# Later transposes of the later field pairs in each group, gathers started before the first weight splits, and deferred loading of the MLP constants

A Trainium2 kernel in raw Bass, reviewed for correctness before it was run.

## The reference

~~~python
import numpy as np
import jax
import jax.numpy as jnp
def _softmax(x, axis=-1):
    return jax.nn.softmax(x, axis=axis)
def _gelu(x):
    return jax.nn.gelu(x, approximate=True)
def _silu(x):
    return jax.nn.silu(x)
def _sigmoid(x):
    return jax.nn.sigmoid(x)
def _layernorm(x, axis=-1, eps=1e-05):
    m = jnp.mean(x, axis=axis, keepdims=True)
    v = jnp.var(x, axis=axis, keepdims=True)
    return (x - m) / jnp.sqrt(v + eps)
def _scatter_add(tgt, idx, src, axis=0):
    return tgt.at[idx].add(src)
def _segment_sum(src, seg, n):
    return jax.ops.segment_sum(src, seg, n)
kernel_name = 'mk_dlrm_tower_d1_rec_r8_325c94'
def setup_inputs(seed: int=0):
    np.random.seed(seed)
    _w = jnp.asarray
    def _rec_inputs():
        import jax
        import jax.numpy as jnp
        _tk = jax.random.key(seed)
        dense_ctx = jax.random.normal(jax.random.fold_in(_tk, 190), (2048, 16), jnp.float32)
        ids = jnp.stack([jax.random.randint(jax.random.fold_in(_tk, 200 + f), (2048,), 0, v, jnp.int32) for f, v in enumerate([12500, 1250, 1250, 125000, 1250, 12500, 125000, 1000, 1000, 125000, 12500, 1250, 12500, 1250, 1000, 1250, 1250, 1250, 1250, 1250, 1000, 1000, 1250, 1000, 1250, 12500, 12500, 1250, 1250, 12500, 1250, 1000, 1000, 1000, 1000, 1250, 1250, 1000, 1000, 1250])], axis=1)
        tbl_0 = 0.05 * jax.random.normal(jax.random.fold_in(_tk, 500 + 0), (12500, 64), jnp.float32)
        tbl_1 = 0.05 * jax.random.normal(jax.random.fold_in(_tk, 500 + 1), (1250, 64), jnp.float32)
        tbl_2 = 0.05 * jax.random.normal(jax.random.fold_in(_tk, 500 + 2), (1250, 64), jnp.float32)
        tbl_3 = 0.05 * jax.random.normal(jax.random.fold_in(_tk, 500 + 3), (125000, 64), jnp.float32)
        tbl_4 = 0.05 * jax.random.normal(jax.random.fold_in(_tk, 500 + 4), (1250, 64), jnp.float32)
        tbl_5 = 0.05 * jax.random.normal(jax.random.fold_in(_tk, 500 + 5), (12500, 64), jnp.float32)
        tbl_6 = 0.05 * jax.random.normal(jax.random.fold_in(_tk, 500 + 6), (125000, 64), jnp.float32)
        tbl_7 = 0.05 * jax.random.normal(jax.random.fold_in(_tk, 500 + 7), (1000, 64), jnp.float32)
        tbl_8 = 0.05 * jax.random.normal(jax.random.fold_in(_tk, 500 + 8), (1000, 64), jnp.float32)
        tbl_9 = 0.05 * jax.random.normal(jax.random.fold_in(_tk, 500 + 9), (125000, 64), jnp.float32)
        tbl_10 = 0.05 * jax.random.normal(jax.random.fold_in(_tk, 500 + 10), (12500, 64), jnp.float32)
        tbl_11 = 0.05 * jax.random.normal(jax.random.fold_in(_tk, 500 + 11), (1250, 64), jnp.float32)
        tbl_12 = 0.05 * jax.random.normal(jax.random.fold_in(_tk, 500 + 12), (12500, 64), jnp.float32)
        tbl_13 = 0.05 * jax.random.normal(jax.random.fold_in(_tk, 500 + 13), (1250, 64), jnp.float32)
        tbl_14 = 0.05 * jax.random.normal(jax.random.fold_in(_tk, 500 + 14), (1000, 64), jnp.float32)
        tbl_15 = 0.05 * jax.random.normal(jax.random.fold_in(_tk, 500 + 15), (1250, 64), jnp.float32)
        tbl_16 = 0.05 * jax.random.normal(jax.random.fold_in(_tk, 500 + 16), (1250, 64), jnp.float32)
        tbl_17 = 0.05 * jax.random.normal(jax.random.fold_in(_tk, 500 + 17), (1250, 64), jnp.float32)
        tbl_18 = 0.05 * jax.random.normal(jax.random.fold_in(_tk, 500 + 18), (1250, 64), jnp.float32)
        tbl_19 = 0.05 * jax.random.normal(jax.random.fold_in(_tk, 500 + 19), (1250, 64), jnp.float32)
        tbl_20 = 0.05 * jax.random.normal(jax.random.fold_in(_tk, 500 + 20), (1000, 64), jnp.float32)
        tbl_21 = 0.05 * jax.random.normal(jax.random.fold_in(_tk, 500 + 21), (1000, 64), jnp.float32)
        tbl_22 = 0.05 * jax.random.normal(jax.random.fold_in(_tk, 500 + 22), (1250, 64), jnp.float32)
        tbl_23 = 0.05 * jax.random.normal(jax.random.fold_in(_tk, 500 + 23), (1000, 64), jnp.float32)
        tbl_24 = 0.05 * jax.random.normal(jax.random.fold_in(_tk, 500 + 24), (1250, 64), jnp.float32)
        tbl_25 = 0.05 * jax.random.normal(jax.random.fold_in(_tk, 500 + 25), (12500, 64), jnp.float32)
        tbl_26 = 0.05 * jax.random.normal(jax.random.fold_in(_tk, 500 + 26), (12500, 64), jnp.float32)
        tbl_27 = 0.05 * jax.random.normal(jax.random.fold_in(_tk, 500 + 27), (1250, 64), jnp.float32)
        tbl_28 = 0.05 * jax.random.normal(jax.random.fold_in(_tk, 500 + 28), (1250, 64), jnp.float32)
        tbl_29 = 0.05 * jax.random.normal(jax.random.fold_in(_tk, 500 + 29), (12500, 64), jnp.float32)
        tbl_30 = 0.05 * jax.random.normal(jax.random.fold_in(_tk, 500 + 30), (1250, 64), jnp.float32)
        tbl_31 = 0.05 * jax.random.normal(jax.random.fold_in(_tk, 500 + 31), (1000, 64), jnp.float32)
        tbl_32 = 0.05 * jax.random.normal(jax.random.fold_in(_tk, 500 + 32), (1000, 64), jnp.float32)
        tbl_33 = 0.05 * jax.random.normal(jax.random.fold_in(_tk, 500 + 33), (1000, 64), jnp.float32)
        tbl_34 = 0.05 * jax.random.normal(jax.random.fold_in(_tk, 500 + 34), (1000, 64), jnp.float32)
        tbl_35 = 0.05 * jax.random.normal(jax.random.fold_in(_tk, 500 + 35), (1250, 64), jnp.float32)
        tbl_36 = 0.05 * jax.random.normal(jax.random.fold_in(_tk, 500 + 36), (1250, 64), jnp.float32)
        tbl_37 = 0.05 * jax.random.normal(jax.random.fold_in(_tk, 500 + 37), (1000, 64), jnp.float32)
        tbl_38 = 0.05 * jax.random.normal(jax.random.fold_in(_tk, 500 + 38), (1000, 64), jnp.float32)
        tbl_39 = 0.05 * jax.random.normal(jax.random.fold_in(_tk, 500 + 39), (1250, 64), jnp.float32)
        _rk = jax.random.fold_in(_tk, 7)
        W_top1 = 0.0354441 * jax.random.normal(jax.random.fold_in(_tk, 801), (796, 512), jnp.float32)
        W_top2 = 0.0441942 * jax.random.normal(jax.random.fold_in(_tk, 802), (512, 256), jnp.float32)
        W_top3 = 0.0625 * jax.random.normal(jax.random.fold_in(_tk, 803), (256, 1), jnp.float32)
        b_top1 = jnp.zeros((512,), jnp.float32)
        b_top2 = jnp.zeros((256,), jnp.float32)
        return (dense_ctx, ids, tbl_0, tbl_1, tbl_2, tbl_3, tbl_4, tbl_5, tbl_6, tbl_7, tbl_8, tbl_9, tbl_10, tbl_11, tbl_12, tbl_13, tbl_14, tbl_15, tbl_16, tbl_17, tbl_18, tbl_19, tbl_20, tbl_21, tbl_22, tbl_23, tbl_24, tbl_25, tbl_26, tbl_27, tbl_28, tbl_29, tbl_30, tbl_31, tbl_32, tbl_33, tbl_34, tbl_35, tbl_36, tbl_37, tbl_38, tbl_39, W_top1, b_top1, W_top2, b_top2, W_top3)
    dense_ctx, ids, tbl_0, tbl_1, tbl_2, tbl_3, tbl_4, tbl_5, tbl_6, tbl_7, tbl_8, tbl_9, tbl_10, tbl_11, tbl_12, tbl_13, tbl_14, tbl_15, tbl_16, tbl_17, tbl_18, tbl_19, tbl_20, tbl_21, tbl_22, tbl_23, tbl_24, tbl_25, tbl_26, tbl_27, tbl_28, tbl_29, tbl_30, tbl_31, tbl_32, tbl_33, tbl_34, tbl_35, tbl_36, tbl_37, tbl_38, tbl_39, W_top1, b_top1, W_top2, b_top2, W_top3 = _rec_inputs()
    def _L0_rec_setup():
        import jax, jax.numpy as jnp
        import numpy as np
        def _pair_indices(num_fields):
            i_idx, j_idx = np.triu_indices(num_fields, k=1)
            return (jnp.asarray(i_idx), jnp.asarray(j_idx))
        key = jax.random.key(seed)
        k1, k2 = jax.random.split(key)
        B, F, D = (256, 40, 64)
        P = F * (F - 1) // 2
        x = jax.random.normal(k1, (B, F, D), dtype=jnp.float32)
        W = jax.random.normal(k2, (P, D, D), dtype=jnp.float32) * (1.0 / np.sqrt(D))
        return {'x': x, 'W': W}
    _L0_rec_all = _L0_rec_setup()
    _L0_rec_in = {k: v for k, v in _L0_rec_all.items() if k in ('W',)}
    del _L0_rec_all
    return {'dense_ctx': dense_ctx, 'ids': ids, 'tbl_0': tbl_0, 'tbl_1': tbl_1, 'tbl_2': tbl_2, 'tbl_3': tbl_3, 'tbl_4': tbl_4, 'tbl_5': tbl_5, 'tbl_6': tbl_6, 'tbl_7': tbl_7, 'tbl_8': tbl_8, 'tbl_9': tbl_9, 'tbl_10': tbl_10, 'tbl_11': tbl_11, 'tbl_12': tbl_12, 'tbl_13': tbl_13, 'tbl_14': tbl_14, 'tbl_15': tbl_15, 'tbl_16': tbl_16, 'tbl_17': tbl_17, 'tbl_18': tbl_18, 'tbl_19': tbl_19, 'tbl_20': tbl_20, 'tbl_21': tbl_21, 'tbl_22': tbl_22, 'tbl_23': tbl_23, 'tbl_24': tbl_24, 'tbl_25': tbl_25, 'tbl_26': tbl_26, 'tbl_27': tbl_27, 'tbl_28': tbl_28, 'tbl_29': tbl_29, 'tbl_30': tbl_30, 'tbl_31': tbl_31, 'tbl_32': tbl_32, 'tbl_33': tbl_33, 'tbl_34': tbl_34, 'tbl_35': tbl_35, 'tbl_36': tbl_36, 'tbl_37': tbl_37, 'tbl_38': tbl_38, 'tbl_39': tbl_39, 'W_top1': W_top1, 'b_top1': b_top1, 'W_top2': W_top2, 'b_top2': b_top2, 'W_top3': W_top3, 'L0_rec_W': _L0_rec_in['W']}
def reference(dense_ctx, ids, tbl_0, tbl_1, tbl_2, tbl_3, tbl_4, tbl_5, tbl_6, tbl_7, tbl_8, tbl_9, tbl_10, tbl_11, tbl_12, tbl_13, tbl_14, tbl_15, tbl_16, tbl_17, tbl_18, tbl_19, tbl_20, tbl_21, tbl_22, tbl_23, tbl_24, tbl_25, tbl_26, tbl_27, tbl_28, tbl_29, tbl_30, tbl_31, tbl_32, tbl_33, tbl_34, tbl_35, tbl_36, tbl_37, tbl_38, tbl_39, W_top1, b_top1, W_top2, b_top2, W_top3, L0_rec_W):
    import jax
    import jax.numpy as jnp
    def _L0_rec_ref(x, W):
        import jax, jax.numpy as jnp
        import numpy as np
        def _pair_indices(num_fields):
            i_idx, j_idx = np.triu_indices(num_fields, k=1)
            return (jnp.asarray(i_idx), jnp.asarray(j_idx))
        B, F, D = x.shape
        i_idx, j_idx = _pair_indices(F)
        vi = x[:, i_idx, :]
        vj = x[:, j_idx, :]
        viW = jnp.einsum('bpd,pde->bpe', vi, W)
        out = jnp.einsum('bpe,bpe->bp', viW, vj)
        return out
    e = jnp.stack([tbl_0[ids[:, 0]], tbl_1[ids[:, 1]], tbl_2[ids[:, 2]], tbl_3[ids[:, 3]], tbl_4[ids[:, 4]], tbl_5[ids[:, 5]], tbl_6[ids[:, 6]], tbl_7[ids[:, 7]], tbl_8[ids[:, 8]], tbl_9[ids[:, 9]], tbl_10[ids[:, 10]], tbl_11[ids[:, 11]], tbl_12[ids[:, 12]], tbl_13[ids[:, 13]], tbl_14[ids[:, 14]], tbl_15[ids[:, 15]], tbl_16[ids[:, 16]], tbl_17[ids[:, 17]], tbl_18[ids[:, 18]], tbl_19[ids[:, 19]], tbl_20[ids[:, 20]], tbl_21[ids[:, 21]], tbl_22[ids[:, 22]], tbl_23[ids[:, 23]], tbl_24[ids[:, 24]], tbl_25[ids[:, 25]], tbl_26[ids[:, 26]], tbl_27[ids[:, 27]], tbl_28[ids[:, 28]], tbl_29[ids[:, 29]], tbl_30[ids[:, 30]], tbl_31[ids[:, 31]], tbl_32[ids[:, 32]], tbl_33[ids[:, 33]], tbl_34[ids[:, 34]], tbl_35[ids[:, 35]], tbl_36[ids[:, 36]], tbl_37[ids[:, 37]], tbl_38[ids[:, 38]], tbl_39[ids[:, 39]]], axis=1)
    z = _L0_rec_ref(e, L0_rec_W)
    z = z.reshape(z.shape[0], -1)
    h = jnp.concatenate([z, dense_ctx], axis=1)
    h = jnp.maximum(h @ W_top1 + b_top1, 0.0)
    h = jnp.maximum(h @ W_top2 + b_top2, 0.0)
    y = h @ W_top3
    return y
_drawn_inputs = setup_inputs
def setup_inputs(seed=0):
    import zlib
    import numpy as np
    out = dict(_drawn_inputs(seed))
    spreads = {'b_top1': (0.0, 0.1), 'b_top2': (0.0, 0.1)}
    factors = {}
    for name, (base, spread) in spreads.items():
        noise = np.random.default_rng([zlib.crc32(name.encode()), seed]).standard_normal(out[name].shape)
        drawn = base * np.exp(spread * noise) if base else spread * noise
        out[name] = jnp.asarray(drawn.astype(out[name].dtype))
    for name, factor in factors.items():
        out[name] = (out[name] * factor).astype(out[name].dtype)
    return out
~~~

## The kernel before

This version passed the check below.

~~~python
import concourse.bass as bass
import concourse.mybir as mybir
import numpy as np
from contextlib import ExitStack
B, F, D, DENSE = 2048, 40, 64, 16
N1, N2 = 512, 256
P128 = 128
GROUPS = 2
GB = B // GROUPS
HALF = 512
CHUNKS = GB // HALF
TILES = GB // P128
PAIRS = F // 2
def block_list():
    out = []
    for k in reversed(range(PAIRS)):
        for i in (2 * k + 1, 2 * k):
            out += [(i, jp) for jp in range(PAIRS - 1, k, -1)]
        out.append((2 * k, k))
    return out
BLOCKS = block_list()
NB = len(BLOCKS)
QUADS = NB // 4
ZQ = 16
ZT = -(-QUADS // ZQ)
DENSE_ROW = 16
W_COLS = 2 * D
LOAD_BLOCKS = 8
FIELDS = F - 1
START = {}
for _n, (_i, _jp) in enumerate(BLOCKS):
    START.setdefault(_i, _n)
COUNT = {i: sum(1 for a, _ in BLOCKS if a == i) for i in START}
def z_place(n, half):
    q, strip = n // 4, n % 4
    return 32 * strip + 2 * (q % ZQ) + half, q // ZQ
U_SLOTS, P_SLOTS, WF_SLOTS, WQ_SLOTS = 3, 8, 2, 3
MLP_STEPS = N1 // P128 + N2 // P128 + 1
def tr_at(r):
    return (r - 1) ** 2 if r >= 2 else -6 + 2 * r
def pe_order():
    steps = []
    for g in range(GROUPS):
        for r in range(PAIRS):
            at = tr_at(r)
            steps.append((g * NB + at - 0.5, ("tr", g, r)))
        for n in range(NB):
            steps.append((g * NB + n, ("main", g, n)))
        for q in range(QUADS):
            at = g * NB + 4 * q + 5.2
            steps.append((min(at, g * NB + NB - 0.6), ("red", g, q)))
        for m in range(MLP_STEPS):
            steps.append((g * NB + NB - 0.55 + 0.001 * m, ("mlp", g, m)))
    return [s for _, s in sorted(steps, key=lambda x: x[0])]
PE_STEPS = pe_order()
U_USES = [s for s in PE_STEPS if s[0] != "red"]
U_AT = {s: k for k, s in enumerate(U_USES)}
def field_seq(g, f):
    return g * FIELDS + (FIELDS - 1 - f)
def hi_key(g, f):
    if f >= FIELDS - 2 and (g or f == FIELDS - 1):
        return g * NB - 0.57 + 0.001 * (FIELDS - 1 - f)
    return g * NB + START[f + 1] + min(0.5 * COUNT[f + 1], 3.0) + 0.1
def act_order():
    steps = []
    for g in range(GROUPS):
        for r in range(PAIRS):
            at = tr_at(r)
            steps.append((g * NB + at - 0.4, ("v", g, r)))
        for f in range(FIELDS):
            steps.append((hi_key(g, f), ("hi", g, f)))
        for q in range(QUADS):
            first = g == 0 and q < WQ_SLOTS
            steps.append((-20 + q if first else g * NB + 4 * q - 8, ("wh", g, q)))
        for t in range(ZT):
            q = min(ZQ * (t + 1), QUADS) - 1
            steps.append((min(g * NB + 4 * q + 5.5, g * NB + NB - 0.58), ("z", g, t)))
        for m in range(MLP_STEPS):
            steps.append((g * NB + NB - 0.55 + 0.001 * m, ("mlp", g, m)))
    return [s for _, s in sorted(steps, key=lambda x: x[0])]
def dve_order():
    steps = []
    for g in range(GROUPS):
        for n in range(NB):
            steps.append((g * NB + n, ("mul", g, n)))
        for f in range(FIELDS):
            steps.append((max(hi_key(g, f) + 0.05, g * NB - 0.01) - 0.00001 * f, ("lo", g, f)))
    return [s for _, s in sorted(steps, key=lambda x: x[0])]
def sp_order():
    steps = []
    for g in range(GROUPS):
        for r in range(PAIRS):
            before = tr_at(r - 1) if r else -8
            steps.append((g * NB + max(before + 0.3, tr_at(r) - 8), ("nat", g, r)))
        for f in range(FIELDS):
            if f >= FIELDS - 2:
                at = g * NB + tr_at(PAIRS - 1 - f // 2) + 0.7 - 0.001 * f
            else:
                at = max(hi_key(g, f + 2) + 0.07, g * NB + 0.001, g * NB + tr_at(PAIRS - 1 - f // 2) - 0.3)
            steps.append((at - 0.00001 * f, ("dup", g, f)))
        for c in range(NB // LOAD_BLOCKS):
            at = g * NB + LOAD_BLOCKS * c - 19
            steps.append((min(at, -18) if g == 0 and c < 2 else at, ("w", g, c)))
    return [s for _, s in sorted(steps, key=lambda x: x[0])]
AHEAD, PACE = 2.5, 3.9
def pool_order():
    total = GROUPS * PAIRS * TILES * 2
    steps, done = [("wl", w) for w in range(WQ_SLOTS)], 0
    for w in range(WQ_SLOTS, GROUPS * QUADS):
        g, q = divmod(w, QUADS)
        pairs = min((4 * q + 3) ** 0.5 + AHEAD, PAIRS)
        need = min(total, max(int((g * PAIRS + pairs) * TILES * 2) + 4, int(PACE * w)))
        steps += [("gather", x) for x in range(done, need)]
        done = max(done, need)
        steps.append(("wl", w))
    return steps
STAGE_TILES = 4
UNIT = STAGE_TILES * 2
def build(nc, ids, tables, dense_t, w_blocks, w1, b1, w2, b2, w3, y):
    fp32, fp32r, i32 = mybir.dt.float32, mybir.dt.float32r, mybir.dt.int32
    ALU = mybir.AluOpType
    ACT = mybir.ActivationFunctionType
    emb = nc.dram_tensor("emb_scratch", [GROUPS, PAIRS, GB, P128], fp32, kind="Internal").ap()
    ctx = ExitStack()
    with ctx:
        def sb(name, shape, dt=fp32):
            return ctx.enter_context(nc.sbuf_tensor(name, shape, dt))
        def sem(name):
            return ctx.enter_context(nc.semaphore(name))
        V = sb("V", [P128, PAIRS, GB])
        dup = sb("dup", [P128, 2, GB])
        hl = sb("hl", [P128, 2, GB], fp32r)
        wf = sb("wf", [P128, WF_SLOTS, LOAD_BLOCKS * W_COLS])
        wh = sb("wh", [P128, WQ_SLOTS, 4 * W_COLS], fp32r)
        wl = sb("wl", [P128, WQ_SLOTS, 4 * W_COLS], fp32r)
        P = sb("P", [P128, P_SLOTS, GB])
        z = sb("z", [P128, ZT, GB])
        w1s = sb("w1s", [P128, ZT, N1])
        w2s = sb("w2s", [P128, N1 // P128, N2])
        w3s = sb("w3s", [P128, N2 // P128])
        b1s = sb("b1s", [P128, N1 // P128])
        b2s = sb("b2s", [P128, N2 // P128])
        stage = sb("stage", [P128, 2, STAGE_TILES, P128])
        nat = sb("nat", [P128, TILES, P128])
        idx = sb("idx", [P128, GROUPS * TILES, F], i32)
        ident = sb("ident", [P128, P128])
        sel = sb("sel", [P128, 62])
        Ups = ctx.enter_context(nc.psum_tensor("Ups", [P128, U_SLOTS, GB], fp32))
        Zps = ctx.enter_context(nc.psum_tensor("Zps", [P128, GB], fp32))
        consts_loaded = sem("consts_loaded")
        idx_loaded = sem("idx_loaded")
        ident_zeroed = sem("ident_zeroed")
        ident_ready = sem("ident_ready")
        sel_zeroed = sem("sel_zeroed")
        sel_ready = sem("sel_ready")
        gathered = [sem("gathered0"), sem("gathered1")]
        emb_written = [sem("emb_written0"), sem("emb_written1")]
        nat_loaded = sem("nat_loaded")
        dup_loaded = [sem("dup_loaded0"), sem("dup_loaded1")]
        wf_loaded = [sem("wf_loaded0"), sem("wf_loaded1")]
        dense_loaded = sem("dense_loaded")
        tr_done = sem("tr_done")
        main_done = sem("main_done")
        red_done = sem("red_done")
        mlp_done = sem("mlp_done")
        mul_done = sem("mul_done")
        lo_done = sem("lo_done")
        v_done = sem("v_done")
        hi_done = sem("hi_done")
        wh_done = sem("wh_done")
        z_done = sem("z_done")
        mlp_out = sem("mlp_out")
        wl_done = sem("wl_done")
        y_written = sem("y_written")
        block = ctx.enter_context(nc.Block())
        def wait(eng, s, value):
            if value > 0:
                eng.wait_ge(s, value)
        @block.sync
        def _(sp):
            sp.dma_start(idx[:, :, :], ids.rearrange("(t p) f -> p t f", p=P128)).then_inc(idx_loaded, 16)
            for dst, src in (
                (w1s[:, :, :], w1), (w2s[:, :, :], w2.rearrange("(k p) n -> p k n", p=P128)),
                (w3s[:, :], w3),
                (b1s[:, :], b1),
                (b2s[:, :], b2),
            ):
                sp.dma_start(dst, src).then_inc(consts_loaded, 16)
            for kind, g, x in sp_order():
                if kind == "w":
                    c = g * (NB // LOAD_BLOCKS) + x
                    wait(sp, wl_done, 2 * (c - 1))
                    wait(sp, wh_done, 2 * (c - 1))
                    for h in range(2):
                        sp.dma_start(wf[D * h:D * h + D, c % WF_SLOTS, :],
                                     w_blocks[:, x * LOAD_BLOCKS * W_COLS:(x + 1) * LOAD_BLOCKS * W_COLS]
                                     ).then_inc(wf_loaded[c % WF_SLOTS], 16)
                elif kind == "nat":
                    m = g * PAIRS + x
                    wait(sp, tr_done, m)
                    wait(sp, emb_written[0], 16 * (m + 1))
                    wait(sp, emb_written[1], 16 * (m + 1))
                    sp.dma_start(nat[:, :, :], emb[g, x].rearrange("(t p) c -> p t c", p=P128)
                                 ).then_inc(nat_loaded, 16)
                else:
                    s = field_seq(g, x)
                    wait(sp, lo_done, s - 1)
                    wait(sp, v_done, g * PAIRS + PAIRS - x // 2)
                    for h in range(2):
                        sp.dma_start(dup[D * h:D * h + D, s % 2, :],
                                     V[D * (x % 2):D * (x % 2) + D, x // 2, :]).then_inc(dup_loaded[s % 2], 16)
            sp.wait_ge(y_written, 16 * GROUPS)
        @block.gpsimd
        def _(pool):
            pool.memset(ident[:, :], 0.0).then_inc(ident_zeroed, 1)
            pool.wait_ge(ident_zeroed, 1)
            pool.affine_select(out=ident[:, :], in_=ident[:, :], compare_op=ALU.not_equal, fill=1.0, base=0,
                               pattern=[[-1, P128]], channel_multiplier=1).then_inc(ident_ready, 1)
            pool.wait_ge(idx_loaded, 16)
            n_units = GROUPS * PAIRS * 2
            def write_out(u):
                g, rest = divmod(u, PAIRS * 2)
                r, h = divmod(rest, 2)
                pool.wait_ge(gathered[u % 2], 16 * UNIT * (u // 2 + 1))
                rows = slice(h * STAGE_TILES * P128, (h + 1) * STAGE_TILES * P128)
                pool.dma_start(emb[g, r, rows, :].rearrange("(t p) c -> p t c", p=P128), stage[:, u % 2, :, :]
                               ).then_inc(emb_written[u % 2], 16)
            for kind, x in pool_order():
                if kind == "gather":
                    u, k = divmod(x, UNIT)
                    g, rest = divmod(u, PAIRS * 2)
                    r, h = divmod(rest, 2)
                    t, f = k // 2, k % 2
                    if k == 0 and u >= 2:
                        pool.wait_ge(emb_written[u % 2], 16 * (u // 2))
                    field = 2 * (PAIRS - 1 - r) + f
                    tile = g * TILES + h * STAGE_TILES + t
                    pool.indirect_dma_start(
                        out=stage[:, u % 2, t, D * f:D * f + D], out_offset=None, in_=tables[field][:, :],
                        in_offset=bass.IndirectOffsetOnAxis(ap=idx[:, tile, field:field + 1], axis=0),
                    ).then_inc(gathered[u % 2], 16)
                    if k == 3 and u >= 1:
                        write_out(u - 1)
                    if u == n_units - 1 and k == UNIT - 1:
                        write_out(u)
                else:
                    c = x // 2
                    pool.wait_ge(wf_loaded[c % WF_SLOTS], 32 * (c // WF_SLOTS + 1))
                    pool.wait_ge(wh_done, x + 1)
                    wait(pool, main_done, 4 * (x - WQ_SLOTS + 1))
                    half = slice((x % 2) * 4 * W_COLS, (x % 2 + 1) * 4 * W_COLS)
                    pool.tensor_tensor(wl[:, x % WQ_SLOTS, :], wf[:, c % WF_SLOTS, half], wh[:, x % WQ_SLOTS, :],
                                       ALU.subtract).then_inc(wl_done, 1)
        @block.scalar
        def _(act):
            act.wait_ge(consts_loaded, 16 * 5)
            for kind, g, x in act_order():
                if kind == "v":
                    slot = U_AT[("tr", g, x)] % U_SLOTS
                    act.wait_ge(tr_done, g * PAIRS + x + 1)
                    if g:
                        act.wait_ge(mul_done, (g - 1) * NB + NB - PAIRS + x + 1)
                    act.copy(V[:, PAIRS - 1 - x, :], Ups[:, slot, :]).then_inc(v_done, 1)
                elif kind == "hi":
                    s = field_seq(g, x)
                    act.wait_ge(dup_loaded[s % 2], 32 * (s // 2 + 1))
                    if s >= 2:
                        g2, f2 = divmod(s - 2, FIELDS)
                        f2 = FIELDS - 1 - f2
                        act.wait_ge(main_done, g2 * NB + START[f2] + COUNT[f2])
                    act.copy(hl[:, s % 2, :], dup[:, s % 2, :]).then_inc(hi_done, 1)
                elif kind == "wh":
                    w = g * QUADS + x
                    c = w // 2
                    act.wait_ge(wf_loaded[c % WF_SLOTS], 32 * (c // WF_SLOTS + 1))
                    wait(act, main_done, 4 * (w - WQ_SLOTS + 1))
                    wait(act, wl_done, w - WQ_SLOTS + 1)
                    half = slice((w % 2) * 4 * W_COLS, (w % 2 + 1) * 4 * W_COLS)
                    act.copy(wh[:, w % WQ_SLOTS, :], wf[:, c % WF_SLOTS, half]).then_inc(wh_done, 1)
                elif kind == "z":
                    act.wait_ge(red_done, g * QUADS + min(ZQ * (x + 1), QUADS))
                    act.copy(z[:, x, :], Zps[:, :]).then_inc(z_done, 1)
                    if x == ZT - 1:
                        act.wait_ge(z_done, (g + 1) * ZT)
                        act.dma_start(z[DENSE_ROW:DENSE_ROW + DENSE, x, :],
                                      dense_t[:, g * GB:(g + 1) * GB]).then_inc(dense_loaded, 16)
                else:
                    slot = U_AT[("mlp", g, x)] % U_SLOTS
                    act.wait_ge(mlp_done, g * MLP_STEPS + x + 1)
                    if x < 4:
                        act.activation(P[:, x, :], Ups[:, slot, :], ACT.Relu, bias=b1s[:, x:x + 1]
                                       ).then_inc(mlp_out, 1)
                    elif x < 6:
                        act.activation(P[:, x, :], Ups[:, slot, :], ACT.Relu, bias=b2s[:, x - 4:x - 3]
                                       ).then_inc(mlp_out, 1)
                    else:
                        act.copy(P[0:1, 6, :], Ups[0:1, slot, :]).then_inc(mlp_out, 1)
                        act.wait_ge(mlp_out, (g + 1) * MLP_STEPS)
                        act.dma_start(y[g * GB:(g + 1) * GB, :].rearrange("n o -> o n"), P[0:1, 6, :]
                                      ).then_inc(y_written, 16)
        @block.vector
        def _(dve):
            dve.memset(sel[:, :], 0.0).then_inc(sel_zeroed, 1)
            dve.wait_ge(sel_zeroed, 1)
            dve.memset(sel[0:D, 30:31], 1.0).then_inc(sel_ready, 1)
            dve.memset(sel[D:P128, 31:32], 1.0).then_inc(sel_ready, 1)
            for kind, g, x in dve_order():
                if kind == "mul":
                    n = g * NB + x
                    slot = U_AT[("main", g, x)] % U_SLOTS
                    dve.wait_ge(main_done, n + 1)
                    dve.wait_ge(v_done, g * PAIRS + PAIRS - BLOCKS[x][1])
                    wait(dve, red_done, (n - P_SLOTS) // 4 + 1)
                    if g and x < P_SLOTS:
                        dve.wait_ge(y_written, 16 * g)
                        dve.wait_ge(mlp_done, MLP_STEPS * g)
                    dve.tensor_tensor(P[:, n % P_SLOTS, :], Ups[:, slot, :], V[:, BLOCKS[x][1], :], ALU.mult
                                      ).then_inc(mul_done, 1)
                else:
                    s = field_seq(g, x)
                    dve.wait_ge(hi_done, s + 1)
                    dve.tensor_tensor(hl[D:P128, s % 2, :], dup[D:P128, s % 2, :], hl[D:P128, s % 2, :], ALU.subtract
                                      ).then_inc(lo_done, 1)
        @block.tensor
        def _(pe):
            pe.wait_ge(ident_ready, 1)
            pe.wait_ge(sel_ready, 2)
            pe.wait_ge(consts_loaded, 16 * 5)
            def wait_slot(step):
                k = U_AT[step] - U_SLOTS
                if k < 0:
                    return
                kind, g, x = U_USES[k]
                if kind == "main":
                    pe.wait_ge(mul_done, g * NB + x + 1)
                elif kind == "tr":
                    pe.wait_ge(v_done, g * PAIRS + x + 1)
                else:
                    pe.wait_ge(mlp_out, g * MLP_STEPS + x + 1)
            for step in PE_STEPS:
                kind, g, x = step
                if kind != "red":
                    wait_slot(step)
                    slot = U_AT[step] % U_SLOTS
                if kind == "tr":
                    m = g * PAIRS + x
                    pe.wait_ge(nat_loaded, 16 * (m + 1))
                    for t in range(TILES):
                        last = pe.transpose(Ups[:, slot, P128 * t:P128 * (t + 1)], nat[:, t, :], ident[:, :])
                    last.then_inc(tr_done, 1)
                elif kind == "main":
                    i = BLOCKS[x][0]
                    w, s = g * QUADS + x // 4, field_seq(g, i)
                    pe.wait_ge(wh_done, w + 1)
                    pe.wait_ge(wl_done, w + 1)
                    pe.wait_ge(lo_done, s + 1)
                    cols = slice((x % 4) * W_COLS, (x % 4 + 1) * W_COLS)
                    for c in range(CHUNKS):
                        out = Ups[:, slot, HALF * c:HALF * (c + 1)]
                        v = hl[:, s % 2, HALF * c:HALF * (c + 1)]
                        pe.matmul(out, wh[:, w % WQ_SLOTS, cols], v, start=True, stop=False)
                        last = pe.matmul(out, wl[:, w % WQ_SLOTS, cols], v, start=False, stop=True)
                    last.then_inc(main_done, 1)
                elif kind == "red":
                    q = x % ZQ
                    pe.wait_ge(mul_done, g * NB + 4 * x + 4)
                    if q == 0:
                        wait(pe, z_done, g * ZT + x // ZQ)
                    for c in range(CHUNKS):
                        for strip in range(4):
                            n = g * NB + 4 * x + strip
                            last = pe.matmul(Zps[32 * strip:32 * strip + 32, HALF * c:HALF * (c + 1)],
                                             sel[:, 30 - 2 * q:62 - 2 * q],
                                             P[:, n % P_SLOTS, HALF * c:HALF * (c + 1)],
                                             start=q == 0, stop=q == ZQ - 1 or x == QUADS - 1)
                    last.then_inc(red_done, 1)
                elif x < 4:
                    for c in range(CHUNKS):
                        for k in range(ZT):
                            if x == 0 and c == 0 and k >= ZT - 2:
                                pe.wait_ge(z_done, g * ZT + k + 1)
                            if x == 0 and c == 0 and k == ZT - 1:
                                pe.wait_ge(dense_loaded, 16 * (g + 1))
                            last = pe.matmul(Ups[:, slot, HALF * c:HALF * (c + 1)],
                                             w1s[:, k, P128 * x:P128 * (x + 1)], z[:, k, HALF * c:HALF * (c + 1)],
                                             start=k == 0, stop=k == ZT - 1)
                    last.then_inc(mlp_done, 1)
                elif x < 6:
                    m = x - 4
                    for c in range(CHUNKS):
                        for k in range(4):
                            if x == 4 and c == 0:
                                pe.wait_ge(mlp_out, g * MLP_STEPS + k + 1)
                            last = pe.matmul(Ups[:, slot, HALF * c:HALF * (c + 1)],
                                             w2s[:, k, P128 * m:P128 * (m + 1)], P[:, k, HALF * c:HALF * (c + 1)],
                                             start=k == 0, stop=k == 3)
                    last.then_inc(mlp_done, 1)
                else:
                    for c in range(CHUNKS):
                        for k in range(2):
                            if c == 0:
                                pe.wait_ge(mlp_out, g * MLP_STEPS + 5 + k)
                            last = pe.matmul(Ups[0:1, slot, HALF * c:HALF * (c + 1)], w3s[:, k:k + 1],
                                             P[:, 4 + k, HALF * c:HALF * (c + 1)], start=k == 0, stop=k == 1)
                    last.then_inc(mlp_done, 1)
def kernel(**inputs):
    import concourse.bacc as bacc
    from concourse.bass_utils import run_bass_kernel_spmd
    W = np.asarray(inputs["L0_rec_W"])
    first = {}
    for i in range(F):
        first[i] = sum(F - 1 - a for a in range(i))
    wb = np.zeros((D, NB, 2, D), W.dtype)
    for n, (i, jp) in enumerate(BLOCKS):
        for half in range(2):
            j = 2 * jp + half
            if j > i:
                wb[:, n, half, :] = W[first[i] + j - i - 1]
    W1 = np.asarray(inputs["W_top1"])
    w1 = np.zeros((P128, ZT, N1), W1.dtype)
    for n, (i, jp) in enumerate(BLOCKS):
        for half in range(2):
            j = 2 * jp + half
            if j > i:
                row, tile = z_place(n, half)
                w1[row, tile] = W1[first[i] + j - i - 1]
    pairs = F * (F - 1) // 2
    w1[DENSE_ROW:DENSE_ROW + DENSE, ZT - 1] = W1[pairs:]
    arrays = {
        "ids": np.ascontiguousarray(inputs["ids"]),
        "dense_t": np.ascontiguousarray(np.asarray(inputs["dense_ctx"]).T),
        "w_blocks": wb.reshape(D, NB * W_COLS),
        "w1": w1,
        "b1": np.ascontiguousarray(np.asarray(inputs["b_top1"]).reshape(-1, P128).T),
        "w2": np.ascontiguousarray(inputs["W_top2"]),
        "b2": np.ascontiguousarray(np.asarray(inputs["b_top2"]).reshape(-1, P128).T),
        "w3": np.ascontiguousarray(np.asarray(inputs["W_top3"]).reshape(-1, P128).T),
    }
    for f in range(F):
        arrays[f"tbl_{f}"] = np.ascontiguousarray(inputs[f"tbl_{f}"])
    nc = bacc.Bacc("TRN2", target_bir_lowering=False, num_devices=1)
    t = {k: nc.dram_tensor(k, a.shape, mybir.dt.from_np(a.dtype), kind="ExternalInput").ap()
         for k, a in arrays.items()}
    y = nc.dram_tensor("y", [B, 1], mybir.dt.float32, kind="ExternalOutput").ap()
    build(nc, t["ids"], [t[f"tbl_{f}"] for f in range(F)], t["dense_t"], t["w_blocks"], t["w1"], t["b1"],
          t["w2"], t["b2"], t["w3"], y)
    r = run_bass_kernel_spmd(nc, [arrays], core_ids=[0])
    return r.results[0]["y"]
~~~

## The change

The change shortens the start of the kernel and smooths its steady state. The MLP weights and biases leave the head of the SP queue and load before the sixth weight chunk, so PE and ACT wait for them only at the first MLP step. Pool gathers its first unit of embedding rows before the first low-part weight splits, and its later lookahead is re-tuned. Transposes of later field pairs move closer to the blocks that consume them, with the staging load, V copy and dup keys following from `tr_at`.

~~~diff
--- before.py
+++ after.py
@@ -36,9 +36,9 @@
     return 32 * strip + 2 * (q % ZQ) + half, q // ZQ
 U_SLOTS, P_SLOTS, WF_SLOTS, WQ_SLOTS = 3, 8, 2, 3
 MLP_STEPS = N1 // P128 + N2 // P128 + 1
 def tr_at(r):
-    return (r - 1) ** 2 if r >= 2 else -6 + 2 * r
+    return max((r - 1) ** 2, r * r - r - 4) if r >= 2 else -6 + 2 * r
 def pe_order():
     steps = []
     for g in range(GROUPS):
         for r in range(PAIRS):
@@ -101,15 +101,16 @@
         for c in range(NB // LOAD_BLOCKS):
             at = g * NB + LOAD_BLOCKS * c - 19
             steps.append((min(at, -18) if g == 0 and c < 2 else at, ("w", g, c)))
     return [s for _, s in sorted(steps, key=lambda x: x[0])]
-AHEAD, PACE = 2.5, 3.9
+AHEAD, PACE = 2.0, 3.9
 def pool_order():
     total = GROUPS * PAIRS * TILES * 2
-    steps, done = [("wl", w) for w in range(WQ_SLOTS)], 0
+    done = UNIT
+    steps = [("gather", x) for x in range(UNIT)] + [("wl", w) for w in range(WQ_SLOTS)]
     for w in range(WQ_SLOTS, GROUPS * QUADS):
         g, q = divmod(w, QUADS)
-        pairs = min((4 * q + 3) ** 0.5 + AHEAD, PAIRS)
+        pairs = min((4 * q + 9) ** 0.5 + AHEAD, PAIRS)
         need = min(total, max(int((g * PAIRS + pairs) * TILES * 2) + 4, int(PACE * w)))
         steps += [("gather", x) for x in range(done, need)]
         done = max(done, need)
         steps.append(("wl", w))
@@ -178,16 +179,17 @@
                 eng.wait_ge(s, value)
         @block.sync
         def _(sp):
             sp.dma_start(idx[:, :, :], ids.rearrange("(t p) f -> p t f", p=P128)).then_inc(idx_loaded, 16)
-            for dst, src in (
-                (w1s[:, :, :], w1), (w2s[:, :, :], w2.rearrange("(k p) n -> p k n", p=P128)),
-                (w3s[:, :], w3),
-                (b1s[:, :], b1),
-                (b2s[:, :], b2),
-            ):
-                sp.dma_start(dst, src).then_inc(consts_loaded, 16)
             for kind, g, x in sp_order():
+                if (kind, g, x) == ("w", 0, 5):
+                    for dst, src in (
+                        (w1s[:, :, :], w1), (w2s[:, :, :], w2.rearrange("(k p) n -> p k n", p=P128)),
+                        (w3s[:, :], w3),
+                        (b1s[:, :], b1),
+                        (b2s[:, :], b2),
+                    ):
+                        sp.dma_start(dst, src).then_inc(consts_loaded, 16)
                 if kind == "w":
                     c = g * (NB // LOAD_BLOCKS) + x
                     wait(sp, wl_done, 2 * (c - 1))
                     wait(sp, wh_done, 2 * (c - 1))
@@ -252,9 +254,8 @@
                     pool.tensor_tensor(wl[:, x % WQ_SLOTS, :], wf[:, c % WF_SLOTS, half], wh[:, x % WQ_SLOTS, :],
                                        ALU.subtract).then_inc(wl_done, 1)
         @block.scalar
         def _(act):
-            act.wait_ge(consts_loaded, 16 * 5)
             for kind, g, x in act_order():
                 if kind == "v":
                     slot = U_AT[("tr", g, x)] % U_SLOTS
                     act.wait_ge(tr_done, g * PAIRS + x + 1)
@@ -285,8 +286,10 @@
                         act.dma_start(z[DENSE_ROW:DENSE_ROW + DENSE, x, :],
                                       dense_t[:, g * GB:(g + 1) * GB]).then_inc(dense_loaded, 16)
                 else:
                     slot = U_AT[("mlp", g, x)] % U_SLOTS
+                    if g == 0 and x == 0:
+                        act.wait_ge(consts_loaded, 16 * 5)
                     act.wait_ge(mlp_done, g * MLP_STEPS + x + 1)
                     if x < 4:
                         act.activation(P[:, x, :], Ups[:, slot, :], ACT.Relu, bias=b1s[:, x:x + 1]
                                        ).then_inc(mlp_out, 1)
@@ -324,9 +327,8 @@
         @block.tensor
         def _(pe):
             pe.wait_ge(ident_ready, 1)
             pe.wait_ge(sel_ready, 2)
-            pe.wait_ge(consts_loaded, 16 * 5)
             def wait_slot(step):
                 k = U_AT[step] - U_SLOTS
                 if k < 0:
                     return
@@ -374,8 +376,10 @@
                                              P[:, n % P_SLOTS, HALF * c:HALF * (c + 1)],
                                              start=q == 0, stop=q == ZQ - 1 or x == QUADS - 1)
                     last.then_inc(red_done, 1)
                 elif x < 4:
+                    if g == 0 and x == 0:
+                        pe.wait_ge(consts_loaded, 16 * 5)
                     for c in range(CHUNKS):
                         for k in range(ZT):
                             if x == 0 and c == 0 and k >= ZT - 2:
                                 pe.wait_ge(z_done, g * ZT + k + 1)
~~~

## The check

The check is the build for the chip, then a run in the instruction-level simulator with its race detector on. The run must end, and the outputs must be finite and agree with the reference within bounds. The ways it can end:

A. it passes
B. a data race: two accesses to the same memory (SBUF, PSUM or DRAM) that nothing orders, a PSUM bank conflict among them
C. a semaphore race: a wait that different increments can meet, or an increment or clear that is not ordered with a wait and can change what the wait sees
D. deadlock or hang: instructions wait on each other for ever, whether the build finds the cycle, the simulator stops, or the run times out
E. NaN or inf turns up in an output or on the way
F. wrong values: finite, but they differ from the reference by more than the check allows
G. a read of memory that was never written or still holds another tile's data, or an access out of bounds
H. the build refuses the kernel: no space, an operand or instruction that the hardware rules do not allow, or a check of the builder such as low-precision accumulation
I. the chip stops the program with an error

## The review, before the run

Each queue runs in order and every order but Pool's is a sort on keys. The main risk is therefore a cross-queue cycle after `tr_at` and `pool_order` moved. Lost ordering from the moved `consts_loaded` waits comes second.

**Transpose timing.** `r*r - r - 4` exceeds `(r-1)**2` only from r = 6 (26 against 25), so r ≤ 5 is unchanged. For r ≥ 6, with k = 19 - r and T = r² - r - 4:
- The nat load sits at T - 8, tr at T - 0.5, v at T - 0.4, and the dup of field 2k+1 at T - 0.3.
- Its hi copy is at r² - r + 3.1 and its first block at r².
- The dup of field 2k sits at max(r² - 2r + 4.17, T - 0.3); at r = 6 the first term is 0.5 smaller. That is after v and after lo of field 2k+2, at r² - 2r + 4.15 (0.5 less at r = 6).
- `wait(sp, lo_done, s - 1)` for field 2k+1 needs lo of field 2k+3, at r² - 3r + 5.15 at the latest, which is earlier.
- nat(r) waits for tr(r-1) at r² - 3r - 2.5, below r² - r - 12 for r ≥ 6 (r = 6: nat 18, tr(5) 15.5).

Each dependency points to a smaller key, so SP, ACT, PE and DVE cannot form a cycle here.

**Pool lookahead.** This place deserves the least trust, because `AHEAD` fell from 2.5 to 2.0.
- Pair r is fully written out once 16(r+1)+4 gathers are issued, because `write_out(u - 1)` runs at k == 3. The `+ 4` in `need` supplies that.
- In group 0, pair r is therefore out before wl(w) once 4w + 9 ≥ (r-1)².
- The preceding wl(w-1) needs blocks only up to 4w - 13 and wh(w-1) at key 4w - 12. That is below r² - 2r - 20, while nat(r) sits at r² - r - 12.
- Tightest count: w = 4 gives pairs = 7.0 and need = 116, exactly what pair 6 requires.
- Group 1: pair 0 needs 340 gathers, reached at w = 88 through `PACE`, while its nat key is 392.3. Pair 4 needs 404, and w = 100 gives exactly 404.
- All 640 gathers are issued by w = 165, before the last nat at key 730.
- The eight leading gathers wait only for `idx_loaded`. `done = UNIT` neither repeats nor skips a gather.

**Constants.** `("w", 0, 5)` occurs once in `sp_order`, at key 21. The five DMAs are issued before that step's waits. `consts_loaded` reaches 80 only when all five have landed, so `16 * 5` cannot be met by a subset. PE first reads w1s under mlp x == 0, after the new wait; w2s and w3s come later on the same queue. ACT first reads b1s in its mlp branch, also after its wait. These buffers have no earlier use. ident and sel keep their own waits.

**PSUM slots.** `U_AT` is rebuilt from the new order, and `wait_slot` looks three uses back to `mul_done`, `v_done` or `mlp_out`. Around a transpose, tr waits for mul T-3 and main T+2 waits for v(r); both are earlier. Three slots of two banks plus Zps fill eight banks, and no slot shares a bank.

**Buffers used again.**
- nat: guarded by `wait(sp, tr_done, m)`.
- dup: guarded by lo of s-2, which follows hi of s-2.
- hl: guarded by `main_done` of field s-2.
- V in group 1: v(r) waits for mul 380 + r, the last reader of that pair. ACT has already waited for every group 0 dup DMA.
- stage: guarded by `emb_written[u % 2]`; emb reads wait for both parities.
- wf, wh, wl: guards unchanged. SP load c needs wl(2c-3), which needs block 8c-21, against key 8c-19.

**Counts.** nat, dup and wf each have one load in flight per semaphore phase, so no later DMA can meet an earlier wait.

**Shapes, space, numerics.** No tile, operand, dtype or arithmetic changed. The matmul order within one slot use and the Zps accumulation are the same. `UNIT` is defined at module level before `pool_order()` is called.

Chances: A 0.92, B 0.02, C 0.01, D 0.03, E 0.003, F 0.007, G 0.005, H 0.004, I 0.001.

Forecast: A

## The result

The version passed the check.

## An earlier try

An earlier version of this change deadlocked:

~~~text
DeadlockException: Deadlock detected!
simulate(): machine quiescent with 6 timeline(s) still parked — deadlock:
  core 0 I-1747: parked on SemWait { wait: SyncWait { sync_type: semaphore, id: 124, ant_name: Some("wh_done"), wait_mode: sem_ge_imm, wait_value: Some(32), wait_reg: None }, receive_overhead_ns: 8 }
  core 0 I-253: parked on SemWait { wait: SyncWait { sync_type: semaphore, id: 122, ant_name: Some("v_done"), wait_mode: sem_ge_imm, wait_value: Some(12), wait_reg: None }, receive_overhead_ns: 0 }
  core 0 I-4093: parked on SemWait { wait: SyncWait { sync_type: semaphore, id: 112, ant_name: Some("dup_loaded1"), wait_mode: sem_ge_imm, wait_value: Some(352), wait_reg: None }, receive_overhead_ns: 4 }
  core 0 I-5577: parked on SemWait { wait: SyncWait { sync_type: semaphore, id: 123, ant_name: Some("hi_done"), wait_mode: sem_ge_imm, wait_value: Some(22), wait_reg: None }, receive_overhead_ns: 7 }
  core 0 I-5580: parked on DeviceAcquire { device: Engine { engine: DVE, component: WAIT_STAGE }, role: OTHER, parts: DeviceParts { mask: 65535, mode: 0 } }
[cut]
~~~

From that version to this one:

~~~diff
--- before.py
+++ after.py
@@ -37,7 +37,7 @@
 U_SLOTS, P_SLOTS, WF_SLOTS, WQ_SLOTS = 3, 8, 2, 3
 MLP_STEPS = N1 // P128 + N2 // P128 + 1
 def tr_at(r):
-    return max((r - 1) ** 2, r * r - 7) if r >= 2 else -6 + 2 * r
+    return max((r - 1) ** 2, r * r - r - 4) if r >= 2 else -6 + 2 * r
 def pe_order():
     steps = []
     for g in range(GROUPS):
@@ -102,7 +102,7 @@
             at = g * NB + LOAD_BLOCKS * c - 19
             steps.append((min(at, -18) if g == 0 and c < 2 else at, ("w", g, c)))
     return [s for _, s in sorted(steps, key=lambda x: x[0])]
-AHEAD, PACE = 1.1, 3.9
+AHEAD, PACE = 2.0, 3.9
 def pool_order():
     total = GROUPS * PAIRS * TILES * 2
     done = UNIT
~~~

## Which parts matter

Each of these was run through the same check:

- the change without its part at lines 182 to 190 (from `for dst, src in (`) of the kernel before: passed the check
- the change without its part at lines 256 to 256 (from `act.wait_ge(consts_loaded, 16 * 5)`) of the kernel before: deadlocked ("DeadlockException: Deadlock detected! / simulate(): machine quiescent with 39 timeline(s) still parked — deadlock: /   core 0 I-3890: parked on SemWait { wait: SyncWait { sync_type: semaphore, id: 100, ant_name: Some("consts_loaded"), wait_mode: sem_ge_imm, wait_value: Some(80), wait_reg: None }, receive_overhead_ns: 4 }")
- the change without its part at lines 328 to 378 (from `pe.wait_ge(consts_loaded, 16 * 5)`) of the kernel before: deadlocked ("DeadlockException: Deadlock detected! / simulate(): machine quiescent with 11 timeline(s) still parked — deadlock: /   core 0 I-1308: parked on SemWait { wait: SyncWait { sync_type: semaphore, id: 124, ant_name: Some("wh_done"), wait_mode: sem_ge_imm, wait_value: Some(4), wait_reg: None }, receive_overhead_ns: 8 }")

## Why

The version does not deadlock because on every in-order queue a producer stands ahead of any wait that depends on it. Two parts of that ordering are tested by runs.

**V copy against hi copy on ACT.**
- With r = 19 - k, ACT holds both v(r) and the hi copy of field 2k+1. That hi copy waits on `dup_loaded`.
- SP issues the dup load only after `wait(sp, v_done, g * PAIRS + PAIRS - x // 2)`, which means v(r). So v(r) must come before that hi copy on ACT.
- For r ≥ 6 the hi key is r² - r + 3.1. The new `r * r - r - 4` puts v at r² - r - 4.4, always 7.5 earlier.

The earlier try had `r * r - 7`, so v sat at r² - 7.4. At r = 10 that is 92.6 against hi at 93.1, still in order. At r = 11 it is 113.6 against 113.1, inverted.
- In ACT's code order, hi of field 17 (s = 21) then stood ahead of v(11).
- hi waited for SP's dup of field 17, and that dup waited for v(11), queued behind hi.
- The printed values agree. `dup_loaded1` 352 is 32 * (21 // 2 + 1), `v_done` 12 is 20 - 8, and `hi_done` 22 is the lo split of s = 21.

**Constants.** The five loads now stand at SP key 21 (8 * 5 - 19), so nothing SP needs before that point may sit behind a wait for them.
- *ACT's head wait kept:* it stands before v(0). On SP, the dup of field 38 (key about -5.34) stands before the loads and waits for `v_done` 1. ACT waits for the loads and SP waits for ACT. That run deadlocked, with a wait for `consts_loaded` 80 parked.
- *PE's head wait kept:* it stands before tr(0). On SP, nat(1) (key -5.7) stands before the loads and waits for `tr_done` 1. PE waits for the loads and SP waits for PE. That run deadlocked. The printed `wh_done` 4 fits Pool at wl(3). wh(3), at ACT key 4, is behind v(0) at -6.4, which also needs `tr_done` 1.
- *Loads left at the head of SP, both waits moved:* this passed. Late loading is therefore not needed for correctness, but once the loads move, both waits must move too.

In this version each engine tests `if g == 0 and x == 0:` in its MLP branch. That comes before PE first reads w1s and before ACT first reads b1s. The five DMAs raise the semaphore to 80 only when all have completed, and the wait is for `16 * 5`. The Trainium skill, "DMA: Bandwidth & Descriptors", says only the full increment of 16 means a DMA's data has landed.

**Pool lookahead.** Pair r is written out after 16(r + 1) + 4 gathers. At w = 4, `need` is int(16 * 7.0) + 4 = 116, exactly enough for pair 6. For r ≥ 6 in group 0 the wl step before that point has wh key 4w - 12 < r² - 2r - 16, below nat(r) at r² - r - 12.

**What is not settled.** The earlier try also had `AHEAD` at 1.1, and both values changed together. By count its Pool order had issued pair 11's 196 gathers before wl(28). The printed `wh_done` 32 fits Pool at wl(31), so Pool was probably not the holder. `AHEAD` 1.1 with the new `tr_at`, `AHEAD` 2.0 with the old one, and the change without the eight leading gathers were not run. No timing is shown, so whether the start became shorter is open.

## On a chip

No run on a chip is shown, so the real accuracy of the fp32r hi/lo split and any gain in time stay open. The Trainium skill, "SBUF — State Buffer", says a VectorE instruction with two SBUF inputs contends with GpSimd reads. The lo splits and Pool's `wl` splits can therefore delay each other on a chip, while the code orders their data by semaphores.

## The review in hindsight

The forecast was right. The deciding step was the key table for r ≥ 6, with v at T - 0.4, dup at T - 0.3 and hi "at r² - r + 3.1". Those keys show that v(r) precedes the hi copy on ACT, the order that the earlier try broke at r = 11.

The review did not single that pair out. It closed that part with "Each dependency points to a smaller key" and gave least trust to `AHEAD`. It could have said that v and hi share one queue with an SP dup between them, and that the margin is 7.5. The waits printed for the failed version point to this formula. `AHEAD` was never run alone.

On the constants it checked counts and first uses. It did not say why SP reaches `("w", 0, 5)` at all. SP needs `tr_done` from PE and `v_done` from ACT first, so both head waits had to go. Two runs, each with one head wait kept, deadlocked.

One bound is off. "That is below r² - 2r - 20" should read r² - 2r - 16. At r = 7, w is 7 and 4w - 12 is 16, not below 15. The conclusion stands, because nat(r) is at r² - r - 12.

## What to carry to other kernels

When an order formula on in-order queues is changed, find each pair on one queue that is linked through another queue, and compare their keys as functions of the trip number. A quadratic key can be in order up to r = 10 and inverted at r = 11. When a load moves later in a queue, list every wait ahead of it there. No engine that serves one of those waits may still be waiting for the load; here both head waits had to move, and keeping either one deadlocked.
